# A change to a kernel

A Trainium2 kernel in raw Bass. Each change is traced through the code before it is run; then its result is given, and at the end why.

## The inputs

The reference program's inputs, by name, type and shape:

~~~text
x: float32 [128, 128, 512]
adj: float32 [128, 128, 128]
L0_gnn_W: float32 [512, 1024]
L1_gnn_W1: float32 [1024, 512]
L1_gnn_b1: float32 [1024]
L1_gnn_gamma: float32 [1024]
L1_gnn_beta: float32 [1024]
L1_gnn_W2: float32 [512, 1024]
L1_gnn_b2: float32 [512]
~~~

## The kernel

This version passes the check below. Parts that the changes do not touch are left out, as marked.

~~~python
from contextlib import ExitStack
import concourse.bass as bass
from concourse import mybir
P = 128
BANK = 512
ALU = mybir.AluOpType
ACT = mybir.ActivationFunctionType
F32 = mybir.dt.float32
F32R = mybir.dt.float32r
F16 = mybir.dt.float16
AX_X = mybir.AxisListType.X
DEG_EPS = 1e-6
LN_EPS = 1e-5
PART_SCALE = 256.0
TINY = 1.1754944e-38
def later(g, n):
    return not isinstance(g, int) or g >= n
def within(g, graphs):
    return not isinstance(g, int) or g < graphs
def loads(g, p):
    return (g - p) * 8 + 16
def two_layer_graph_kernel(nc, x_pair, adj_pair, W0T, W1T, b1, gamma_beta, W2T, b2, out):
    GRAPHS, NODES, D = out.shape
    DH = W1T.shape[1]
    KD = D // P
    KH = DH // P
    K0 = 2 * KD
    HALVES = DH // BANK
    ADJ_AHEAD, X_AHEAD = 4, 3
    assert NODES == P and x_pair.shape == (GRAPHS, P, 2 * D) and D == BANK and DH == 2 * BANK and GRAPHS % 2 == 0 and GRAPHS >= 8
    with ExitStack() as ctx:
        def sb(name, shape, dt=F32):
            return ctx.enter_context(nc.sbuf_tensor(name, shape, dt))
        def sem(name):
            return ctx.enter_context(nc.semaphore(name))
        w0_hi = sb("w0_hi", [P, K0, D], F32R)
        w0_lo = sb("w0_lo", [P, K0, D], F32R)
# ... lines 38 to 54 left out
        x_in = sb("x_in", [P, 2, 2 * D])
        adj_in = sb("adj_in", [P, 2, 2 * P])
        adj_norm = sb("adj_norm", [P, P])
        deg = sb("deg", [P, 3])
        adjT_norm = sb("adjT_norm", [P, P])
        incT = sb("incT", [P, P])
        count = sb("count", [P, 3])
        incT_be = sb("incT_be", [P, P + 2])
# ... lines 63 to 66 left out
        dn = sb("dn", [P, 2, 2])
        xT_hi = sb("xT_hi", [P, D], F32R)
        xT_lo = sb("xT_lo", [P, D], F32R)
        aggT_hi = sb("aggT_hi", [P, D], F32R)
        aggT_lo = sb("aggT_lo", [P, D], F32R)
        r0 = sb("r0", [P, D])
        x1 = sb("x1", [P, 2, D])
        x1_hi = sb("x1_hi", [P, D], F16)
# ... lines 75 to 98 left out
        def bank(name):
            return ctx.enter_context(nc.psum_tensor(name, [P, BANK], F32))
        l0_ps = bank("l0_ps")
        h_ps = [bank("h_ps0"), bank("h_ps1")]
        y_ps = bank("y_ps")
        adj_ps = bank("adj_ps")
        gx_ps = bank("gx_ps")
        gz_ps = [bank("gz_ps0"), bank("gz_ps1")]
        agg_ps = h_ps[0]
        PIECES = 4
        w0_loaded = [sem(f"w0_loaded{j}") for j in range(PIECES)]
        w1_loaded = [sem(f"w1_loaded{j}") for j in range(PIECES)]
        w2_loaded = [sem(f"w2_loaded{j}") for j in range(PIECES)]
        scales_loaded, bias_loaded = sem("scales_loaded"), sem("bias_loaded")
        consts, ident_made = sem("consts"), sem("ident_made")
        w_hi_done, w_lo_done = sem("w_hi_done"), sem("w_lo_done")
        v_multiplied, v_added = sem("v_multiplied"), sem("v_added")
        v_ready, v_copied = sem("v_ready"), sem("v_copied")
        x_loaded = [sem("x_loaded0"), sem("x_loaded1")]
# ... lines 118 to 120 left out
        adj_normed = sem("adj_normed")
        adj_transposed = sem("adj_transposed")
        inc_made, count_guarded, count_inverted = sem("inc_made"), sem("count_guarded"), sem("count_inverted")
        adjT_done, inc_be_done, w_col_done = sem("adjT_done"), sem("inc_be_done"), sem("w_col_done")
        xT_hi_done, xT_lo_done = sem("xT_hi_done"), sem("xT_lo_done")
        agg_ready, aggT_hi_done, aggT_lo_done = sem("agg_ready"), sem("aggT_hi_done"), sem("aggT_lo_done")
        G_ready, G_hi_done, G_lo_done, dsum_done = (
            sem("G_ready"), sem("G_hi_done"), sem("G_lo_done"), sem("dsum_done"))
        d_guarded, d_positive, d_inverted, dn_done, dq_done = (
            sem("d_guarded"), sem("d_positive"), sem("d_inverted"), sem("dn_done"), sem("dq_done"))
        l0_ready, r0_done, st0_done, mv0_done, sd0_done, rs0_done, x1_done = (
            sem("l0_ready"), sem("r0_done"), sem("st0_done"), sem("mv0_done"), sem("sd0_done"),
            sem("rs0_done"), sem("x1_done"))
# ... lines 134 to 136 left out
        h_biased = [sem("h_biased0"), sem("h_biased1")]
# ... lines 138 to 145 left out
        y_ready, r1_done, st1_done, mv1_done, sd1_done, rs1_done, nb1_done, y_done = (
            sem("y_ready"), sem("r1_done"), sem("st1_done"), sem("mv1_done"), sem("sd1_done"),
            sem("rs1_done"), sem("nb1_done"), sem("y_done"))
        parts = []
        for j in range(PIECES):
            ks = slice(j * K0 // PIECES, (j + 1) * K0 // PIECES)
            parts.append((stage_a[:, ks, :], w0_hi[:, ks, :], w0_lo[:, ks, :], None, w0_loaded[j]))
        for j in range(PIECES):
# ... lines 154 to 160 left out
        def _(sp):
            def load_adj(g, p):
                if later(g, 2):
                    sp.wait_ge(adj_normed, g - 1)
                    sp.wait_ge(inc_made, g - 1)
                    sp.wait_ge(w_col_done, g - 1)
                sp.dma_start(adj_in[:, p, :], adj_pair[g]).then_inc(adj_loaded[p], 16)
            def load_x(g, p):
                if later(g, 2):
                    sp.wait_ge(r0_done, g - 1)
                    sp.wait_ge(agg_ready, g - 1)
                    sp.wait_ge(xT_lo_done, g - 1)
                sp.dma_start(x_in[:, p, :], x_pair[g]).then_inc(x_loaded[p], 16)
            def store(g, p):
                sp.wait_ge(y_done, g + 1)
                sp.dma_start(out[g], y_out[:, p, :]).then_inc(stored[p], 16)
            def iteration(i, e):
                if within(i + ADJ_AHEAD, GRAPHS):
                    load_adj(i + ADJ_AHEAD, e)
                if within(i + X_AHEAD, GRAPHS):
                    load_x(i + X_AHEAD, 1 - e)
                store(i, e)
            load_adj(0, 0)
            load_x(0, 0)
            w0_dram = W0T.rearrange("(k p) n -> p k n", p=P)
            w1_dram = W1T.rearrange("(k p) n -> p k n", p=P)
            w2_dram = W2T.rearrange("(k p) n -> p k n", p=P)
            for j in range(PIECES):
                ks = slice(j * K0 // PIECES, (j + 1) * K0 // PIECES)
                sp.dma_start(stage_a[:, ks, :], w0_dram[:, ks, :]).then_inc(w0_loaded[j], 16)
            load_adj(1, 1)
            load_x(1, 1)
            for j in range(PIECES):
                ks = slice(j * KD // PIECES, (j + 1) * KD // PIECES)
                sp.dma_start(stage_b[:, ks, :], w1_dram[:, ks, :]).then_inc(w1_loaded[j], 16)
            for j in range(PIECES):
                sp.wait_ge(w_lo_done, j + 1)
                ks = slice(j * KH // PIECES, (j + 1) * KH // PIECES)
                sp.dma_start(stage_a[:, ks, :], w2_dram[:, ks, :]).then_inc(w2_loaded[j], 16)
            load_adj(2, 0)
            load_adj(3, 1)
# ... lines 202 to 207 left out
            for i in range(GRAPHS - ADJ_AHEAD - 2, GRAPHS):
                iteration(i, i % 2)
            sp.wait_ge(stored[0], 8 * GRAPHS)
            sp.wait_ge(stored[1], 8 * GRAPHS)
        @block.gpsimd
        def _(pool):
            nc.gpsimd.memset(ident[:, :], 0.0).then_inc(consts, 1)
            nc.gpsimd.memset(ones[:, :], 1.0).then_inc(consts, 1)
            nc.gpsimd.memset(eps_col[:, :], LN_EPS).then_inc(consts, 1)
# ... lines 217 to 242 left out
        def _(pe):
            def hi_passes(ps, hi, w_hi, w_lo, first):
                for k in range(len(w_hi)):
                    nc.tensor.matmul(ps[:, :], hi[:, k * P:(k + 1) * P], w_hi[k], start=(first and k == 0), stop=False)
                    nc.tensor.matmul(ps[:, :], hi[:, k * P:(k + 1) * P], w_lo[k], start=False, stop=False)
            def lo_passes(ps, lo, w_hi, last):
                for k in range(len(w_hi)):
                    done = nc.tensor.matmul(ps[:, :], lo[:, k * P:(k + 1) * P], w_hi[k], start=False,
                                            stop=(last and k == len(w_hi) - 1))
                return done
# ... lines 253 to 257 left out
            def lo_by_G(ps, lo, p):
                for k in range(BANK // P):
                    c = slice(k * P, (k + 1) * P)
                    done = nc.tensor.matmul(ps[:, c], lo[:, c], G_hi[:, p, :], start=False, stop=(k == BANK // P - 1))
                return done
            def transpose_adj(g):
                if later(g, 1):
                    pe.wait_ge(G_lo_done, g)
                    pe.wait_ge(dsum_done, g)
                pe.wait_ge(adj_normed, g + 1)
                nc.tensor.transpose(adj_ps[:, 0:P], adj_norm[:, :], ident[:, :]).then_inc(adj_transposed, 1)
            def aggregate_x(g, p):
                pe.wait_ge(x_loaded[p], loads(g, p))
                if later(g, 1):
                    pe.wait_ge(aggT_lo_done, g)
                if later(g, 2):
                    pe.wait_ge(h_biased[0], g - 1)
                pe.wait_ge(adjT_done, g + 1)
                for k in range(KD):
                    last = nc.tensor.matmul(agg_ps[:, k * P:(k + 1) * P], x_in[:, p, k * P:(k + 1) * P],
                                            adjT_norm[:, :], start=True, stop=True)
                last.then_inc(agg_ready, 1)
            def make_G(g):
                pe.wait_ge(adjT_done, g + 1)
                pe.wait_ge(w_col_done, g + 1)
                pe.wait_ge(inc_be_done, g + 1)
                nc.tensor.matmul(adj_ps[:, 0:P + 2], incT[:, :], incT_be[:, :], start=True, stop=True).then_inc(
                    G_ready, 1)
            def layer0(g):
                if later(g, 1):
                    pe.wait_ge(r0_done, g)
                else:
                    pe.wait_ge(w_lo_done, W1_AT // 2)
                pe.wait_ge(xT_hi_done, g + 1)
                hi_passes(l0_ps, xT_hi, [w0_hi[:, k, :] for k in range(KD)], [w0_lo[:, k, :] for k in range(KD)], True)
                if not later(g, 1):
                    pe.wait_ge(w_lo_done, W1_AT)
                pe.wait_ge(aggT_hi_done, g + 1)
                hi_passes(l0_ps, aggT_hi, [w0_hi[:, k, :] for k in range(KD, K0)],
                          [w0_lo[:, k, :] for k in range(KD, K0)], False)
                pe.wait_ge(xT_lo_done, g + 1)
                lo_passes(l0_ps, xT_lo, [w0_hi[:, k, :] for k in range(KD)], False)
                pe.wait_ge(aggT_lo_done, g + 1)
                lo_passes(l0_ps, aggT_lo, [w0_hi[:, k, :] for k in range(KD, K0)], True).then_inc(l0_ready, 1)
            def aggregate_x1(g, p):
                if later(g, 1):
                    pe.wait_ge(gxT_lo_done, g)
                if isinstance(g, int) and g == 1:
                    pe.wait_ge(v_copied, 1)
                pe.wait_ge(G_lo_done, g + 1)
                pe.wait_ge(x1_hi_done, g + 1)
                hi_by_G(gx_ps, x1_hi, p)
                pe.wait_ge(x1_lo_done, g + 1)
                lo_by_G(gx_ps, x1_lo, p).then_inc(gx_ready, 1)
            def layer1_w1(g):
                if within(g + 1, GRAPHS):
                    pe.wait_ge(aggT_lo_done, g + 2)
                for n in range(HALVES):
                    if later(g, 1):
                        pe.wait_ge(h_biased[n], g)
                    else:
                        pe.wait_ge(w_lo_done, W2_AT)
                    if n == 0:
                        pe.wait_ge(gxT_hi_done, g + 1)
                    cols = slice(n * BANK, (n + 1) * BANK)
                    hi_passes(h_ps[n], gxT_hi, [w1_hi[:, k, cols] for k in range(KD)],
                              [w1_lo[:, k, cols] for k in range(KD)], True)
                    if n == 0:
                        pe.wait_ge(gxT_lo_done, g + 1)
                    lo_passes(h_ps[n], gxT_lo, [w1_hi[:, k, cols] for k in range(KD)], True).then_inc(h_ready[n], 1)
            def aggregate_z(g, p):
                for n in range(2):
# ... lines 330 to 341 left out
            def layer1_w2(g):
                if later(g, 1):
                    pe.wait_ge(r1_done, g)
                else:
                    pe.wait_ge(w_lo_done, len(parts))
                for n in range(2):
                    ks = range(n * KH // 2, (n + 1) * KH // 2)
# ... lines 349 to 353 left out
            def layer1_w2_rest(g):
                pe.wait_ge(gzT_lo_done[1], g + 1)
                lo_passes(y_ps, gzT_lo[:, BANK:DH], [w2_hi[:, k, :] for k in range(KH // 2, KH)], True).then_inc(
                    y_ready, 1)
            pe.wait_ge(ident_made, 1)
            transpose_adj(0)
            aggregate_x(0, 0)
            make_G(0)
            transpose_adj(1)
            layer0(0)
            aggregate_x(1, 1)
            make_G(1)
            transpose_adj(2)
            aggregate_x1(0, 0)
            layer1_w1(0)
            def iteration(i, e):
                if within(i + 1, GRAPHS):
                    layer0(i + 1)
                if within(i + 2, GRAPHS):
                    aggregate_x(i + 2, e)
                aggregate_z(i, e)
                if within(i + 2, GRAPHS):
                    make_G(i + 2)
                if not later(i, 1):
                    spread_v()
                layer1_w2(i)
                if within(i + 1, GRAPHS):
                    aggregate_x1(i + 1, 1 - e)
                layer1_w2_rest(i)
                if within(i + 3, GRAPHS):
                    transpose_adj(i + 3)
                if within(i + 1, GRAPHS):
                    layer1_w1(i + 1)
            iteration(0, 0)
# ... lines 388 to 394 left out
        def _(act):
            def relu(g, n):
                act.wait_ge(h_biased[n], g + 1)
                c = slice(n * BANK, (n + 1) * BANK)
                nc.scalar.activation(h[:, c], h[:, c], ACT.Relu).then_inc(h_relued[n], 1)
            def root_h(g):
                act.wait_ge(mvh_done, g + 1)
                if later(g, 1):
                    act.wait_ge(nbh_done, g)
                    act.wait_ge(z_done, g * 2)
                nc.scalar.activation(sdh[:, 0:1], mvh[:, 1:2], ACT.Sqrt, bias=eps_scaled[:, :],
                                     scale=PART_SCALE ** -2).then_inc(sdh_done, 1)
# ... lines 407 to 414 left out
            def gzT_high(g):
                for n in range(2):
                    act.wait_ge(gz_ready[n], g + 1)
                    if later(g, 1):
                        act.wait_ge(y_ready, g)
                    c = slice(n * BANK, (n + 1) * BANK)
                    nc.scalar.activation(gzT_hi[:, c], gz_ps[n][:, :], ACT.Identity).then_inc(gzT_hi_done[n], 1)
            def root0(g):
                act.wait_ge(mv0_done, g + 1)
                nc.scalar.activation(sd0[:, 0:1], mv0[:, 1:2], ACT.Sqrt, bias=eps_col[:, :]).then_inc(sd0_done, 1)
            def x1_high(g, p):
                act.wait_ge(x1_done, g + 1)
                if later(g, 1):
                    act.wait_ge(gx_ready, g)
                nc.scalar.activation(x1_hi[:, :], x1[:, p, :], ACT.Identity, scale=PART_SCALE).then_inc(x1_hi_done, 1)
            def G_high(g, p):
                act.wait_ge(G_ready, g + 1)
                if later(g, 2):
                    act.wait_ge(gz_ready[1], g - 1)
                nc.scalar.activation(G_hi[:, p, :], adj_ps[:, 0:P], ACT.Identity, scale=PART_SCALE).then_inc(
                    G_hi_done, 1)
            def adjT_copy(g):
                act.wait_ge(adj_transposed, g + 1)
                if later(g, 1):
                    act.wait_ge(agg_ready, g)
                nc.scalar.activation(adjT_norm[:, :], adj_ps[:, 0:P], ACT.Identity).then_inc(adjT_done, 1)
            def xT_high(g, p):
                act.wait_ge(x_loaded[p], loads(g, p))
                if later(g, 1):
                    act.wait_ge(l0_ready, g)
                nc.scalar.activation(xT_hi[:, :], x_in[:, p, D:2 * D], ACT.Identity).then_inc(xT_hi_done, 1)
            def gxT_high(g):
                act.wait_ge(gx_ready, g + 1)
                if later(g, 1):
                    act.wait_ge(h_ready[1], g)
                nc.scalar.activation(gxT_hi[:, :], gx_ps[:, :], ACT.Identity).then_inc(gxT_hi_done, 1)
            def aggT_high(g):
                act.wait_ge(agg_ready, g + 1)
                if later(g, 1):
                    act.wait_ge(l0_ready, g)
                nc.scalar.activation(aggT_hi[:, :], agg_ps[:, :], ACT.Identity).then_inc(aggT_hi_done, 1)
            def root1(g):
                act.wait_ge(mv1_done, g + 1)
                nc.scalar.activation(sd1[:, 0:1], mv1[:, 1:2], ACT.Sqrt, bias=eps_col[:, :]).then_inc(sd1_done, 1)
            def normalise_out(g, p):
                act.wait_ge(nb1_done, g + 1)
                if later(g, 2):
                    act.wait_ge(stored[p], loads(g, p) - 16)
                nc.scalar.activation(y_out[:, p, :], r1[:, :], ACT.Identity, bias=nb1[:, :], scale=sd1[:, 1:2]).then_inc(
                    y_done, 1)
            def weights_high(first, end):
                for n in range(first, end):
                    source, hi, _, k, loaded = parts[n]
                    act.wait_ge(loaded, 16)
                    if n == W2_AT:
                        act.wait_ge(scales_loaded, 16)
                    if k is None:
                        nc.scalar.activation(hi, source, ACT.Identity).then_inc(w_hi_done, 1)
                    else:
                        nc.scalar.activation(hi, source, ACT.Identity, scale=scales[:, 0, k:k + 1]).then_inc(w_hi_done, 1)
            act.wait_ge(consts, 5)
            nc.scalar.activation(root_warm[:, :], eps_col[:, :], ACT.Sqrt)
            adjT_copy(0)
            xT_high(0, 0)
            weights_high(0, 1)
            G_high(0, 0)
            aggT_high(0)
            weights_high(1, W1_AT)
            adjT_copy(1)
            weights_high(W1_AT, W1_AT + 2)
            aggT_high(1)
            root0(0)
            xT_high(1, 1)
            x1_high(0, 0)
            G_high(1, 1)
            adjT_copy(2)
            weights_high(W1_AT + 2, W2_AT)
            gxT_high(0)
            weights_high(W2_AT, len(parts))
            relu(0, 0)
            def iteration(i, e):
                root_h(i)
                z_high(i)
                if within(i + 2, GRAPHS):
                    aggT_high(i + 2)
                gzT_high(i)
                if within(i + 2, GRAPHS):
                    xT_high(i + 2, e)
                if within(i + 1, GRAPHS):
                    root0(i + 1)
                if within(i + 2, GRAPHS):
                    G_high(i + 2, e)
                if within(i + 1, GRAPHS):
                    x1_high(i + 1, 1 - e)
                    gxT_high(i + 1)
                if within(i + 3, GRAPHS):
                    adjT_copy(i + 3)
                if within(i + 1, GRAPHS):
                    relu(i + 1, 0)
                root1(i)
                normalise_out(i, e)
# ... lines 516 to 523 left out
        def _(dve):
            def sum_adj(g, p):
                dve.wait_ge(adj_loaded[p], loads(g, p))
                nc.vector.reduce_sum(deg[:, 0:1], adj_in[:, p, 0:P], axis=AX_X).then_inc(deg_summed, 1)
            def invert_deg(g, h_stats=None):
                dve.wait_ge(deg_summed, g + 1)
                if h_stats is not None:
                    dve.wait_ge(sth_done, h_stats * 2 + 2)
                nc.vector.tensor_scalar_max(deg[:, 1:2], deg[:, 0:1], DEG_EPS).then_inc(deg_guarded, 1)
                if h_stats is not None:
                    aggregate_h()
                dve.wait_ge(deg_guarded, g + 1)
                nc.vector.reciprocal(deg[:, 2:3], deg[:, 1:2]).then_inc(deg_inverted, 1)
            def scale_adj(g, p):
                if later(g, 1):
                    dve.wait_ge(adj_transposed, g)
                dve.wait_ge(deg_inverted, g + 1)
                nc.vector.tensor_scalar_mul(adj_norm[:, :], adj_in[:, p, 0:P], deg[:, 2:3]).then_inc(adj_normed, 1)
            def incidence(g, p, stats1=None):
                dve.wait_ge(adj_loaded[p], loads(g, p))
                if later(g, 1):
                    dve.wait_ge(G_ready, g)
                if stats1 is not None:
                    dve.wait_ge(st1_done, stats1 + 1)
                nc.vector.tensor_scalar(incT[:, :], adj_in[:, p, P:2 * P], 0.0, 0.0, ALU.not_equal, ALU.add,
                                        accum_out=count[:, 0:1]).then_inc(inc_made, 1)
                if stats1 is not None:
                    aggregate1()
                nc.vector.tensor_copy(incT_be[:, P:P + 1], adj_in[:, p, P:P + 1]).then_inc(w_col_done, 1)
                dve.wait_ge(inc_made, g + 1)
                nc.vector.tensor_scalar_max(count[:, 1:2], count[:, 0:1], 1.0).then_inc(count_guarded, 1)
                dve.wait_ge(count_guarded, g + 1)
                nc.vector.reciprocal(count[:, 2:3], count[:, 1:2]).then_inc(count_inverted, 1)
                dve.wait_ge(count_inverted, g + 1)
                nc.vector.tensor_scalar_mul(incT_be[:, 0:P], incT[:, :], count[:, 2:3]).then_inc(inc_be_done, 1)
            def copy_G(g, p):
                dve.wait_ge(G_hi_done, g + 1)
                if later(g, 2):
                    dve.wait_ge(gz_ready[1], g - 1)
                nc.vector.scalar_tensor_tensor(out=G_lo[:, p, :], in0=adj_ps[:, 0:P], scalar=PART_SCALE,
                                               in1=G_hi[:, p, :], op0=ALU.mult, op1=ALU.subtract).then_inc(
                    G_lo_done, 1)
                if later(g, 1):
                    dve.wait_ge(dq_done, g)
                nc.vector.tensor_copy(dsum[:, :], adj_ps[:, P:P + 2]).then_inc(dsum_done, 1)
            def degrees(g, p):
                dve.wait_ge(dsum_done, g + 1)
                nc.vector.tensor_scalar_max(dcol[:, 0:1], dsum[:, 0:1], TINY).then_inc(d_guarded, 1)
                nc.vector.tensor_scalar(dcol[:, 1:2], dsum[:, 0:1], 0.0, PART_SCALE ** -2, ALU.is_gt,
                                        ALU.mult).then_inc(d_positive, 1)
                dve.wait_ge(d_guarded, g + 1)
                nc.vector.reciprocal(dcol[:, 2:3], dcol[:, 0:1]).then_inc(d_inverted, 1)
                dve.wait_ge(d_positive, g + 1)
                dve.wait_ge(d_inverted, g + 1)
                nc.vector.tensor_tensor(dn[:, p, 0:1], dcol[:, 1:2], dcol[:, 2:3], ALU.mult).then_inc(dn_done, 1)
                dve.wait_ge(dn_done, g + 1)
                nc.vector.scalar_tensor_tensor(out=dn[:, p, 1:2], in0=dn[:, p, 0:1], scalar=PART_SCALE ** 2,
                                               in1=dsum[:, 1:2], op0=ALU.mult, op1=ALU.mult).then_inc(dq_done, 1)
            def xT_low(g, p):
                dve.wait_ge(xT_hi_done, g + 1)
                nc.vector.tensor_tensor(xT_lo[:, :], x_in[:, p, D:2 * D], xT_hi[:, :].bitcast(F32), ALU.subtract).then_inc(
                    xT_lo_done, 1)
            def aggT_low(g, stats0=None):
                dve.wait_ge(aggT_hi_done, g + 1)
                if stats0 is not None:
                    dve.wait_ge(st0_done, stats0 + 1)
                nc.vector.tensor_tensor(aggT_lo[:, :], agg_ps[:, :], aggT_hi[:, :].bitcast(F32),
                                        ALU.subtract).then_inc(aggT_lo_done, 1)
                if stats0 is not None:
                    aggregate0()
            def gxT_low(g):
                dve.wait_ge(gxT_hi_done, g + 1)
                nc.vector.tensor_tensor(gxT_lo[:, :], gx_ps[:, :], gxT_hi[:, :].bitcast(F32),
                                        ALU.subtract).then_inc(gxT_lo_done, 1)
            def gzT_low(g):
                for n in range(2):
                    dve.wait_ge(gzT_hi_done[n], g + 1)
                    c = slice(n * BANK, (n + 1) * BANK)
                    nc.vector.tensor_tensor(gzT_lo[:, c], gz_ps[n][:, :], gzT_hi[:, c].bitcast(F32),
                                            ALU.subtract).then_inc(gzT_lo_done[n], 1)
            def residual0(g, p):
                dve.wait_ge(l0_ready, g + 1)
                if later(g, 1):
                    dve.wait_ge(x1_done, g)
                nc.vector.scalar_tensor_tensor(out=r0[:, :], in0=l0_ps[:, :], scalar=0.0, in1=x_in[:, p, 0:D],
                                               op0=ALU.max, op1=ALU.add).then_inc(r0_done, 1)
                dve.wait_ge(r0_done, g + 1)
                nc.vector.bn_stats(st0[:, :], r0[:, :]).then_inc(st0_done, 1)
            def aggregate0():
                nc.vector.bn_aggr(mv0[:, :], st0[:, :]).then_inc(mv0_done, 1)
            def normalise_x1(g, p):
# ... lines 615 to 619 left out
                nc.vector.tensor_scalar(x1[:, p, :], r0[:, :], mv0[:, 0:1], sd0[:, 1:2], ALU.subtract,
                                        ALU.mult).then_inc(x1_done, 1)
            def x1_low(g, p):
                dve.wait_ge(x1_hi_done, g + 1)
                nc.vector.scalar_tensor_tensor(out=x1_lo[:, :], in0=x1[:, p, :], scalar=PART_SCALE, in1=x1_hi[:, :],
                                               op0=ALU.mult, op1=ALU.subtract).then_inc(x1_lo_done, 1)
            def z_low(g):
                for n in range(2):
                    c = slice(n * BANK, (n + 1) * BANK)
                    if later(g, 1):
                        dve.wait_ge(z_lo_done, g * 2)
                    dve.wait_ge(rsh_done, g + 1)
                    nc.vector.tensor_scalar(z[:, c], h[:, c], mvh[:, 0:1], sdh[:, 1:2], ALU.subtract,
                                            ALU.mult).then_inc(z_done, 1)
                for n in range(2):
                    c = slice(n * BANK, (n + 1) * BANK)
                    dve.wait_ge(z_done, g * 2 + 2)
                    dve.wait_ge(z_hi_done, g * 2 + (n + 1))
                    nc.vector.tensor_tensor(z_lo[:, c], z[:, c], z_hi[:, c], ALU.subtract).then_inc(z_lo_done, 1)
            def bias_h(g, p, n):
                dve.wait_ge(h_ready[n], g + 1)
                dve.wait_ge(dn_done, g + 1)
                if later(g, 1):
                    dve.wait_ge(z_hi_done, g * 2)
                    dve.wait_ge(z_done, g * 2)
                c = slice(n * BANK, (n + 1) * BANK)
                nc.vector.scalar_tensor_tensor(out=h[:, c], in0=h_ps[n][:, :], scalar=dn[:, p, 0:1], in1=b1_all[:, c],
                                               op0=ALU.mult, op1=ALU.add).then_inc(h_biased[n], 1)
            def relu1(g):
                dve.wait_ge(h_biased[1], g + 1)
                nc.vector.tensor_scalar_max(h[:, BANK:DH], h[:, BANK:DH], 0.0).then_inc(h_relued[1], 1)
            def stats_h(g, n):
                dve.wait_ge(h_relued[n], g + 1)
                nc.vector.bn_stats(sth[:, n, :], h[:, n * BANK:(n + 1) * BANK]).then_inc(sth_done, 1)
            def aggregate_h():
                nc.vector.bn_aggr(mvh[:, :], sth[:, :, :].rearrange("p a b -> p (a b)")).then_inc(mvh_done, 1)
            def scales_h(g):
                dve.wait_ge(sdh_done, g + 1)
                nc.vector.reciprocal(sdh[:, 1:2], sdh[:, 0:1]).then_inc(rsh_done, 1)
                dve.wait_ge(rsh_done, g + 1)
                nc.vector.scalar_tensor_tensor(out=nbh[:, :], in0=mvh[:, 0:1], scalar=-1.0, in1=sdh[:, 1:2],
                                               op0=ALU.mult, op1=ALU.mult).then_inc(nbh_done, 1)
# ... lines 662 to 684 left out
            def scales1(g):
                dve.wait_ge(sd1_done, g + 1)
                nc.vector.reciprocal(sd1[:, 1:2], sd1[:, 0:1]).then_inc(rs1_done, 1)
                dve.wait_ge(rs1_done, g + 1)
                nc.vector.scalar_tensor_tensor(out=nb1[:, :], in0=mv1[:, 0:1], scalar=-1.0, in1=sd1[:, 1:2],
                                               op0=ALU.mult, op1=ALU.mult).then_inc(nb1_done, 1)
            def weights_low(first, end):
                for n in range(first, end):
                    source, hi, lo, k, _ = parts[n]
                    dve.wait_ge(w_hi_done, n + 1)
                    if k is None:
                        nc.vector.tensor_tensor(lo, source, hi.bitcast(F32), ALU.subtract).then_inc(w_lo_done, 1)
                    else:
                        nc.vector.scalar_tensor_tensor(out=lo, in0=source, scalar=scales[:, 0, k:k + 1],
                                                       in1=hi.bitcast(F32), op0=ALU.mult,
                                                       op1=ALU.subtract).then_inc(w_lo_done, 1)
            sum_adj(0, 0)
            invert_deg(0)
            scale_adj(0, 0)
            dve.wait_ge(consts, 5)
            incidence(0, 0)
            xT_low(0, 0)
            weights_low(0, 1)
            copy_G(0, 0)
            aggT_low(0)
            weights_low(1, W1_AT)
            sum_adj(1, 1)
            invert_deg(1)
            scale_adj(1, 1)
            incidence(1, 1)
            degrees(0, 0)
            weights_low(W1_AT, W1_AT + 2)
            residual0(0, 0)
            aggT_low(1, stats0=0)
            normalise_x1(0, 0)
            xT_low(1, 1)
            x1_low(0, 0)
            copy_G(1, 1)
            sum_adj(2, 0)
            invert_deg(2)
            scale_adj(2, 0)
            weights_low(W1_AT + 2, W2_AT)
            gxT_low(0)
            incidence(2, 0)
            degrees(1, 1)
            weights_low(W2_AT, W2_AT + KH // 2)
            dve.wait_ge(bias_loaded, 32)
            bias_h(0, 0, 0)
            sum_adj(3, 1)
            weights_low(W2_AT + KH // 2, len(parts))
            stats_h(0, 0)
            def iteration(i, e):
                bias_h(i, e, 1)
                relu1(i)
                stats_h(i, 1)
                if within(i + 3, GRAPHS):
                    invert_deg(i + 3, h_stats=i)
                else:
                    dve.wait_ge(sth_done, i * 2 + 2)
                    aggregate_h()
                scales_h(i)
                z_low(i)
                if within(i + 1, GRAPHS):
                    residual0(i + 1, 1 - e)
                if within(i + 2, GRAPHS):
                    aggT_low(i + 2, stats0=i + 1)
                elif within(i + 1, GRAPHS):
                    dve.wait_ge(st0_done, i + 2)
                    aggregate0()
                gzT_low(i)
                if not later(i, 1):
                    dve.wait_ge(v_ready, 1)
                    nc.vector.tensor_copy(v_all[:, :], gx_ps[:, :]).then_inc(v_copied, 1)
                if within(i + 1, GRAPHS):
                    normalise_x1(i + 1, 1 - e)
                if within(i + 2, GRAPHS):
                    xT_low(i + 2, e)
                if within(i + 1, GRAPHS):
                    x1_low(i + 1, 1 - e)
                if within(i + 2, GRAPHS):
                    copy_G(i + 2, e)
                if within(i + 3, GRAPHS):
                    scale_adj(i + 3, 1 - e)
                if not later(i, 1):
                    dve.wait_ge(v_copied, 1)
                base(i, e)
                if within(i + 1, GRAPHS):
                    gxT_low(i + 1)
                residual1(i, e)
                if within(i + 2, GRAPHS):
                    degrees(i + 2, e)
                if within(i + 1, GRAPHS):
                    bias_h(i + 1, 1 - e, 0)
                if within(i + 3, GRAPHS):
                    incidence(i + 3, 1 - e, stats1=i)
                else:
                    dve.wait_ge(st1_done, i + 1)
                    aggregate1()
                if within(i + 1, GRAPHS):
                    stats_h(i + 1, 0)
                scales1(i)
                if within(i + 4, GRAPHS):
                    sum_adj(i + 4, e)
            iteration(0, 0)
            iteration(1, 1)
            with dve.Fori(2, GRAPHS - 4, 2) as i:
# ... lines 791 to 794 left out
def kernel(**inputs):
# ... lines 796 to 814 left out
    for name, a in laid_out.items():
        a = np.ascontiguousarray(a)
        arrays[f"in_{name}"] = a
        args.append(nc.dram_tensor(f"in_{name}", a.shape, mybir.dt.from_np(a.dtype), kind="ExternalInput").ap())
    out = nc.dram_tensor("out_0", x.shape, F32, kind="ExternalOutput").ap()
# ... lines 820 to 823 left out
~~~

## The check

Each version is built for the chip and then run in the instruction-level simulator with its race detector on. The run must end, and the outputs must be finite and agree with the reference within bounds. A version can fail by a data race, a semaphore race, a deadlock, NaN or inf, wrong values, a read of memory that it has not written, or a refusal by the build. The simulator fills memory that was never written with NaN and refuses most reads of bytes that still belong to an earlier tile.

## Change 1, to the kernel above

~~~diff
--- before.py
+++ after.py
@@ -56,7 +56,8 @@
         adj_in = sb("adj_in", [P, 2, 2 * P])
         adj_norm = sb("adj_norm", [P, P])
         deg = sb("deg", [P, 3])
-        adjT_norm = sb("adjT_norm", [P, P])
+        adjT_hi = sb("adjT_hi", [P, P], F32R)
+        adjT_lo = sb("adjT_lo", [P, P], F32R)
         incT = sb("incT", [P, P])
         count = sb("count", [P, 3])
         incT_be = sb("incT_be", [P, P + 2])
@@ -67,8 +68,8 @@
         dn = sb("dn", [P, 2, 2])
         xT_hi = sb("xT_hi", [P, D], F32R)
         xT_lo = sb("xT_lo", [P, D], F32R)
-        aggT_hi = sb("aggT_hi", [P, D], F32R)
-        aggT_lo = sb("aggT_lo", [P, D], F32R)
+        xw_hi = sb("xw_hi", [P, D], F32R)
+        xw_lo = sb("xw_lo", [P, D], F32R)
         r0 = sb("r0", [P, D])
         x1 = sb("x1", [P, 2, D])
         x1_hi = sb("x1_hi", [P, D], F16)
@@ -104,7 +105,7 @@
         adj_ps = bank("adj_ps")
         gx_ps = bank("gx_ps")
         gz_ps = [bank("gz_ps0"), bank("gz_ps1")]
-        agg_ps = h_ps[0]
+        xw_ps = h_ps[0]
         PIECES = 4
         w0_loaded = [sem(f"w0_loaded{j}") for j in range(PIECES)]
         w1_loaded = [sem(f"w1_loaded{j}") for j in range(PIECES)]
@@ -121,9 +122,10 @@
         adj_normed = sem("adj_normed")
         adj_transposed = sem("adj_transposed")
         inc_made, count_guarded, count_inverted = sem("inc_made"), sem("count_guarded"), sem("count_inverted")
-        adjT_done, inc_be_done, w_col_done = sem("adjT_done"), sem("inc_be_done"), sem("w_col_done")
+        adjT_hi_done, adjT_lo_done = sem("adjT_hi_done"), sem("adjT_lo_done")
+        inc_be_done, w_col_done = sem("inc_be_done"), sem("w_col_done")
         xT_hi_done, xT_lo_done = sem("xT_hi_done"), sem("xT_lo_done")
-        agg_ready, aggT_hi_done, aggT_lo_done = sem("agg_ready"), sem("aggT_hi_done"), sem("aggT_lo_done")
+        xw_ready, xw_hi_done, xw_lo_done = sem("xw_ready"), sem("xw_hi_done"), sem("xw_lo_done")
         G_ready, G_hi_done, G_lo_done, dsum_done = (
             sem("G_ready"), sem("G_hi_done"), sem("G_lo_done"), sem("dsum_done"))
         d_guarded, d_positive, d_inverted, dn_done, dq_done = (
@@ -146,8 +148,9 @@
         y_ready, r1_done, st1_done, mv1_done, sd1_done, rs1_done, nb1_done, y_done = (
             sem("y_ready"), sem("r1_done"), sem("st1_done"), sem("mv1_done"), sem("sd1_done"),
             sem("rs1_done"), sem("nb1_done"), sem("y_done"))
+        W0_ORDER = [2, 3, 0, 1]
         parts = []
-        for j in range(PIECES):
+        for j in W0_ORDER:
             ks = slice(j * K0 // PIECES, (j + 1) * K0 // PIECES)
             parts.append((stage_a[:, ks, :], w0_hi[:, ks, :], w0_lo[:, ks, :], None, w0_loaded[j]))
         for j in range(PIECES):
@@ -168,7 +171,6 @@
             def load_x(g, p):
                 if later(g, 2):
                     sp.wait_ge(r0_done, g - 1)
-                    sp.wait_ge(agg_ready, g - 1)
                     sp.wait_ge(xT_lo_done, g - 1)
                 sp.dma_start(x_in[:, p, :], x_pair[g]).then_inc(x_loaded[p], 16)
             def store(g, p):
@@ -185,7 +187,7 @@
             w0_dram = W0T.rearrange("(k p) n -> p k n", p=P)
             w1_dram = W1T.rearrange("(k p) n -> p k n", p=P)
             w2_dram = W2T.rearrange("(k p) n -> p k n", p=P)
-            for j in range(PIECES):
+            for j in W0_ORDER:
                 ks = slice(j * K0 // PIECES, (j + 1) * K0 // PIECES)
                 sp.dma_start(stage_a[:, ks, :], w0_dram[:, ks, :]).then_inc(w0_loaded[j], 16)
             load_adj(1, 1)
@@ -194,7 +196,7 @@
                 ks = slice(j * KD // PIECES, (j + 1) * KD // PIECES)
                 sp.dma_start(stage_b[:, ks, :], w1_dram[:, ks, :]).then_inc(w1_loaded[j], 16)
             for j in range(PIECES):
-                sp.wait_ge(w_lo_done, j + 1)
+                sp.wait_ge(w_lo_done, W0_ORDER.index(j) + 1)
                 ks = slice(j * KH // PIECES, (j + 1) * KH // PIECES)
                 sp.dma_start(stage_a[:, ks, :], w2_dram[:, ks, :]).then_inc(w2_loaded[j], 16)
             load_adj(2, 0)
@@ -261,44 +263,39 @@
                     done = nc.tensor.matmul(ps[:, c], lo[:, c], G_hi[:, p, :], start=False, stop=(k == BANK // P - 1))
                 return done
             def transpose_adj(g):
-                if later(g, 1):
-                    pe.wait_ge(G_lo_done, g)
-                    pe.wait_ge(dsum_done, g)
+                pe.wait_ge(G_lo_done, g + 1)
+                pe.wait_ge(dsum_done, g + 1)
                 pe.wait_ge(adj_normed, g + 1)
                 nc.tensor.transpose(adj_ps[:, 0:P], adj_norm[:, :], ident[:, :]).then_inc(adj_transposed, 1)
-            def aggregate_x(g, p):
-                pe.wait_ge(x_loaded[p], loads(g, p))
-                if later(g, 1):
-                    pe.wait_ge(aggT_lo_done, g)
-                if later(g, 2):
-                    pe.wait_ge(h_biased[0], g - 1)
-                pe.wait_ge(adjT_done, g + 1)
-                for k in range(KD):
-                    last = nc.tensor.matmul(agg_ps[:, k * P:(k + 1) * P], x_in[:, p, k * P:(k + 1) * P],
-                                            adjT_norm[:, :], start=True, stop=True)
-                last.then_inc(agg_ready, 1)
             def make_G(g):
-                pe.wait_ge(adjT_done, g + 1)
+                if later(g, 1):
+                    pe.wait_ge(adjT_lo_done, g)
                 pe.wait_ge(w_col_done, g + 1)
                 pe.wait_ge(inc_be_done, g + 1)
                 nc.tensor.matmul(adj_ps[:, 0:P + 2], incT[:, :], incT_be[:, :], start=True, stop=True).then_inc(
                     G_ready, 1)
             def layer0(g):
-                if later(g, 1):
-                    pe.wait_ge(r0_done, g)
+                a, b = range(KD), range(KD, K0)
+                if later(g, 1):
+                    pe.wait_ge(h_biased[0], g)
                 else:
                     pe.wait_ge(w_lo_done, W1_AT // 2)
                 pe.wait_ge(xT_hi_done, g + 1)
-                hi_passes(l0_ps, xT_hi, [w0_hi[:, k, :] for k in range(KD)], [w0_lo[:, k, :] for k in range(KD)], True)
-                if not later(g, 1):
+                hi_passes(xw_ps, xT_hi, [w0_hi[:, k, :] for k in b], [w0_lo[:, k, :] for k in b], True)
+                pe.wait_ge(xT_lo_done, g + 1)
+                lo_passes(xw_ps, xT_lo, [w0_hi[:, k, :] for k in b], True).then_inc(xw_ready, 1)
+                if later(g, 1):
+                    pe.wait_ge(r0_done, g)
+                else:
                     pe.wait_ge(w_lo_done, W1_AT)
-                pe.wait_ge(aggT_hi_done, g + 1)
-                hi_passes(l0_ps, aggT_hi, [w0_hi[:, k, :] for k in range(KD, K0)],
-                          [w0_lo[:, k, :] for k in range(KD, K0)], False)
-                pe.wait_ge(xT_lo_done, g + 1)
-                lo_passes(l0_ps, xT_lo, [w0_hi[:, k, :] for k in range(KD)], False)
-                pe.wait_ge(aggT_lo_done, g + 1)
-                lo_passes(l0_ps, aggT_lo, [w0_hi[:, k, :] for k in range(KD, K0)], True).then_inc(l0_ready, 1)
+                hi_passes(l0_ps, xT_hi, [w0_hi[:, k, :] for k in a], [w0_lo[:, k, :] for k in a], True)
+                lo_passes(l0_ps, xT_lo, [w0_hi[:, k, :] for k in a], False)
+                pe.wait_ge(adjT_lo_done, g + 1)
+                pe.wait_ge(xw_hi_done, g + 1)
+                nc.tensor.matmul(l0_ps[:, :], adjT_hi[:, :], xw_hi[:, :], start=False, stop=False)
+                nc.tensor.matmul(l0_ps[:, :], adjT_lo[:, :], xw_hi[:, :], start=False, stop=False)
+                pe.wait_ge(xw_lo_done, g + 1)
+                nc.tensor.matmul(l0_ps[:, :], adjT_hi[:, :], xw_lo[:, :], start=False, stop=True).then_inc(l0_ready, 1)
             def aggregate_x1(g, p):
                 if later(g, 1):
                     pe.wait_ge(gxT_lo_done, g)
@@ -310,8 +307,7 @@
                 pe.wait_ge(x1_lo_done, g + 1)
                 lo_by_G(gx_ps, x1_lo, p).then_inc(gx_ready, 1)
             def layer1_w1(g):
-                if within(g + 1, GRAPHS):
-                    pe.wait_ge(aggT_lo_done, g + 2)
+                pe.wait_ge(xw_lo_done, g + 1)
                 for n in range(HALVES):
                     if later(g, 1):
                         pe.wait_ge(h_biased[n], g)
@@ -356,21 +352,16 @@
                 lo_passes(y_ps, gzT_lo[:, BANK:DH], [w2_hi[:, k, :] for k in range(KH // 2, KH)], True).then_inc(
                     y_ready, 1)
             pe.wait_ge(ident_made, 1)
+            make_G(0)
             transpose_adj(0)
-            aggregate_x(0, 0)
-            make_G(0)
+            layer0(0)
+            make_G(1)
             transpose_adj(1)
-            layer0(0)
-            aggregate_x(1, 1)
-            make_G(1)
-            transpose_adj(2)
             aggregate_x1(0, 0)
             layer1_w1(0)
             def iteration(i, e):
                 if within(i + 1, GRAPHS):
                     layer0(i + 1)
-                if within(i + 2, GRAPHS):
-                    aggregate_x(i + 2, e)
                 aggregate_z(i, e)
                 if within(i + 2, GRAPHS):
                     make_G(i + 2)
@@ -380,8 +371,8 @@
                 if within(i + 1, GRAPHS):
                     aggregate_x1(i + 1, 1 - e)
                 layer1_w2_rest(i)
-                if within(i + 3, GRAPHS):
-                    transpose_adj(i + 3)
+                if within(i + 2, GRAPHS):
+                    transpose_adj(i + 2)
                 if within(i + 1, GRAPHS):
                     layer1_w1(i + 1)
             iteration(0, 0)
@@ -433,11 +424,11 @@
                     act.wait_ge(gz_ready[1], g - 1)
                 nc.scalar.activation(G_hi[:, p, :], adj_ps[:, 0:P], ACT.Identity, scale=PART_SCALE).then_inc(
                     G_hi_done, 1)
-            def adjT_copy(g):
+            def adjT_high(g):
                 act.wait_ge(adj_transposed, g + 1)
                 if later(g, 1):
-                    act.wait_ge(agg_ready, g)
-                nc.scalar.activation(adjT_norm[:, :], adj_ps[:, 0:P], ACT.Identity).then_inc(adjT_done, 1)
+                    act.wait_ge(l0_ready, g)
+                nc.scalar.activation(adjT_hi[:, :], adj_ps[:, 0:P], ACT.Identity).then_inc(adjT_hi_done, 1)
             def xT_high(g, p):
                 act.wait_ge(x_loaded[p], loads(g, p))
                 if later(g, 1):
@@ -448,11 +439,11 @@
                 if later(g, 1):
                     act.wait_ge(h_ready[1], g)
                 nc.scalar.activation(gxT_hi[:, :], gx_ps[:, :], ACT.Identity).then_inc(gxT_hi_done, 1)
-            def aggT_high(g):
-                act.wait_ge(agg_ready, g + 1)
+            def xw_high(g):
+                act.wait_ge(xw_ready, g + 1)
                 if later(g, 1):
                     act.wait_ge(l0_ready, g)
-                nc.scalar.activation(aggT_hi[:, :], agg_ps[:, :], ACT.Identity).then_inc(aggT_hi_done, 1)
+                nc.scalar.activation(xw_hi[:, :], xw_ps[:, :], ACT.Identity).then_inc(xw_hi_done, 1)
             def root1(g):
                 act.wait_ge(mv1_done, g + 1)
                 nc.scalar.activation(sd1[:, 0:1], mv1[:, 1:2], ACT.Sqrt, bias=eps_col[:, :]).then_inc(sd1_done, 1)
@@ -474,29 +465,27 @@
                         nc.scalar.activation(hi, source, ACT.Identity, scale=scales[:, 0, k:k + 1]).then_inc(w_hi_done, 1)
             act.wait_ge(consts, 5)
             nc.scalar.activation(root_warm[:, :], eps_col[:, :], ACT.Sqrt)
-            adjT_copy(0)
             xT_high(0, 0)
+            G_high(0, 0)
             weights_high(0, 1)
-            G_high(0, 0)
-            aggT_high(0)
+            adjT_high(0)
             weights_high(1, W1_AT)
-            adjT_copy(1)
+            xw_high(0)
             weights_high(W1_AT, W1_AT + 2)
-            aggT_high(1)
+            G_high(1, 1)
             root0(0)
+            x1_high(0, 0)
             xT_high(1, 1)
-            x1_high(0, 0)
-            G_high(1, 1)
-            adjT_copy(2)
+            adjT_high(1)
             weights_high(W1_AT + 2, W2_AT)
             gxT_high(0)
             weights_high(W2_AT, len(parts))
             relu(0, 0)
             def iteration(i, e):
+                if within(i + 1, GRAPHS):
+                    xw_high(i + 1)
                 root_h(i)
                 z_high(i)
-                if within(i + 2, GRAPHS):
-                    aggT_high(i + 2)
                 gzT_high(i)
                 if within(i + 2, GRAPHS):
                     xT_high(i + 2, e)
@@ -507,8 +496,8 @@
                 if within(i + 1, GRAPHS):
                     x1_high(i + 1, 1 - e)
                     gxT_high(i + 1)
-                if within(i + 3, GRAPHS):
-                    adjT_copy(i + 3)
+                if within(i + 2, GRAPHS):
+                    adjT_high(i + 2)
                 if within(i + 1, GRAPHS):
                     relu(i + 1, 0)
                 root1(i)
@@ -583,24 +572,28 @@
                 dve.wait_ge(xT_hi_done, g + 1)
                 nc.vector.tensor_tensor(xT_lo[:, :], x_in[:, p, D:2 * D], xT_hi[:, :].bitcast(F32), ALU.subtract).then_inc(
                     xT_lo_done, 1)
-            def aggT_low(g, stats0=None):
-                dve.wait_ge(aggT_hi_done, g + 1)
-                if stats0 is not None:
-                    dve.wait_ge(st0_done, stats0 + 1)
-                nc.vector.tensor_tensor(aggT_lo[:, :], agg_ps[:, :], aggT_hi[:, :].bitcast(F32),
-                                        ALU.subtract).then_inc(aggT_lo_done, 1)
-                if stats0 is not None:
-                    aggregate0()
+            def xw_low(g):
+                dve.wait_ge(xw_hi_done, g + 1)
+                nc.vector.tensor_tensor(xw_lo[:, :], xw_ps[:, :], xw_hi[:, :].bitcast(F32), ALU.subtract).then_inc(
+                    xw_lo_done, 1)
+            def adjT_low(g):
+                dve.wait_ge(adjT_hi_done, g + 1)
+                nc.vector.tensor_tensor(adjT_lo[:, :], adj_ps[:, 0:P], adjT_hi[:, :].bitcast(F32),
+                                        ALU.subtract).then_inc(adjT_lo_done, 1)
             def gxT_low(g):
                 dve.wait_ge(gxT_hi_done, g + 1)
                 nc.vector.tensor_tensor(gxT_lo[:, :], gx_ps[:, :], gxT_hi[:, :].bitcast(F32),
                                         ALU.subtract).then_inc(gxT_lo_done, 1)
-            def gzT_low(g):
+            def gzT_low(g, stats0=None):
                 for n in range(2):
                     dve.wait_ge(gzT_hi_done[n], g + 1)
+                    if stats0 is not None and n == 0:
+                        dve.wait_ge(st0_done, stats0 + 1)
                     c = slice(n * BANK, (n + 1) * BANK)
                     nc.vector.tensor_tensor(gzT_lo[:, c], gz_ps[n][:, :], gzT_hi[:, c].bitcast(F32),
                                             ALU.subtract).then_inc(gzT_lo_done[n], 1)
+                    if stats0 is not None and n == 0:
+                        aggregate0()
             def residual0(g, p):
                 dve.wait_ge(l0_ready, g + 1)
                 if later(g, 1):
@@ -623,7 +616,7 @@
                 dve.wait_ge(x1_hi_done, g + 1)
                 nc.vector.scalar_tensor_tensor(out=x1_lo[:, :], in0=x1[:, p, :], scalar=PART_SCALE, in1=x1_hi[:, :],
                                                op0=ALU.mult, op1=ALU.subtract).then_inc(x1_lo_done, 1)
-            def z_low(g):
+            def z_full(g):
                 for n in range(2):
                     c = slice(n * BANK, (n + 1) * BANK)
                     if later(g, 1):
@@ -631,6 +624,7 @@
                     dve.wait_ge(rsh_done, g + 1)
                     nc.vector.tensor_scalar(z[:, c], h[:, c], mvh[:, 0:1], sdh[:, 1:2], ALU.subtract,
                                             ALU.mult).then_inc(z_done, 1)
+            def z_low(g):
                 for n in range(2):
                     c = slice(n * BANK, (n + 1) * BANK)
                     dve.wait_ge(z_done, g * 2 + 2)
@@ -698,31 +692,31 @@
                         nc.vector.scalar_tensor_tensor(out=lo, in0=source, scalar=scales[:, 0, k:k + 1],
                                                        in1=hi.bitcast(F32), op0=ALU.mult,
                                                        op1=ALU.subtract).then_inc(w_lo_done, 1)
+            dve.wait_ge(consts, 5)
+            incidence(0, 0)
             sum_adj(0, 0)
             invert_deg(0)
             scale_adj(0, 0)
-            dve.wait_ge(consts, 5)
-            incidence(0, 0)
             xT_low(0, 0)
+            copy_G(0, 0)
             weights_low(0, 1)
-            copy_G(0, 0)
-            aggT_low(0)
+            adjT_low(0)
             weights_low(1, W1_AT)
+            incidence(1, 1)
             sum_adj(1, 1)
             invert_deg(1)
             scale_adj(1, 1)
-            incidence(1, 1)
+            xw_low(0)
             degrees(0, 0)
             weights_low(W1_AT, W1_AT + 2)
+            copy_G(1, 1)
             residual0(0, 0)
-            aggT_low(1, stats0=0)
+            dve.wait_ge(st0_done, 1)
+            aggregate0()
+            adjT_low(1)
             normalise_x1(0, 0)
+            x1_low(0, 0)
             xT_low(1, 1)
-            x1_low(0, 0)
-            copy_G(1, 1)
-            sum_adj(2, 0)
-            invert_deg(2)
-            scale_adj(2, 0)
             weights_low(W1_AT + 2, W2_AT)
             gxT_low(0)
             incidence(2, 0)
@@ -730,28 +724,28 @@
             weights_low(W2_AT, W2_AT + KH // 2)
             dve.wait_ge(bias_loaded, 32)
             bias_h(0, 0, 0)
-            sum_adj(3, 1)
+            sum_adj(2, 0)
             weights_low(W2_AT + KH // 2, len(parts))
             stats_h(0, 0)
             def iteration(i, e):
                 bias_h(i, e, 1)
                 relu1(i)
                 stats_h(i, 1)
-                if within(i + 3, GRAPHS):
-                    invert_deg(i + 3, h_stats=i)
+                if within(i + 2, GRAPHS):
+                    invert_deg(i + 2, h_stats=i)
                 else:
                     dve.wait_ge(sth_done, i * 2 + 2)
                     aggregate_h()
                 scales_h(i)
+                z_full(i)
+                if within(i + 1, GRAPHS):
+                    xw_low(i + 1)
                 z_low(i)
                 if within(i + 1, GRAPHS):
                     residual0(i + 1, 1 - e)
-                if within(i + 2, GRAPHS):
-                    aggT_low(i + 2, stats0=i + 1)
-                elif within(i + 1, GRAPHS):
-                    dve.wait_ge(st0_done, i + 2)
-                    aggregate0()
-                gzT_low(i)
+                    gzT_low(i, stats0=i + 1)
+                else:
+                    gzT_low(i)
                 if not later(i, 1):
                     dve.wait_ge(v_ready, 1)
                     nc.vector.tensor_copy(v_all[:, :], gx_ps[:, :]).then_inc(v_copied, 1)
@@ -763,8 +757,7 @@
                     x1_low(i + 1, 1 - e)
                 if within(i + 2, GRAPHS):
                     copy_G(i + 2, e)
-                if within(i + 3, GRAPHS):
-                    scale_adj(i + 3, 1 - e)
+                    scale_adj(i + 2, e)
                 if not later(i, 1):
                     dve.wait_ge(v_copied, 1)
                 base(i, e)
@@ -772,6 +765,7 @@
                     gxT_low(i + 1)
                 residual1(i, e)
                 if within(i + 2, GRAPHS):
+                    adjT_low(i + 2)
                     degrees(i + 2, e)
                 if within(i + 1, GRAPHS):
                     bias_h(i + 1, 1 - e, 0)
@@ -783,8 +777,8 @@
                 if within(i + 1, GRAPHS):
                     stats_h(i + 1, 0)
                 scales1(i)
-                if within(i + 4, GRAPHS):
-                    sum_adj(i + 4, e)
+                if within(i + 3, GRAPHS):
+                    sum_adj(i + 3, 1 - e)
             iteration(0, 0)
             iteration(1, 1)
             with dve.Fori(2, GRAPHS - 4, 2) as i:
~~~

### Trace

1. Hunks in order.
- Buffers: `adjT_norm` becomes `adjT_hi`/`adjT_lo` [128,128] F32R. `aggT_hi`/`aggT_lo` become `xw_hi`/`xw_lo`, and `agg_ps` becomes `xw_ps = h_ps[0]`.
- Semaphores: `adjT_done` splits into `adjT_hi_done`/`adjT_lo_done`; the agg trio becomes the xw trio.
- `W0_ORDER = [2, 3, 0, 1]` drives `parts`, the W0 loads and the W2 reload wait.
- `load_x` drops the `agg_ready` wait.
- PE: `transpose_adj` now follows `make_G`, `aggregate_x` is gone, `layer0` computes xw first and then multiplies by adjT, and `layer1_w1` waits `xw_lo_done`. The prologue and iteration orders change.
- ACT: `adjT_high`, `xw_high`, a new prologue order, and `xw_high(i + 1)` heading the iteration.
- DVE: `xw_low`, `adjT_low`, `gzT_low(stats0)`, `z_full` split from `z_low`, a new prologue, and the degree work one graph later.

2. Algebra. Before, `agg_ps` chunk k = x_k.T @ adjT, i.e. (adj x).T, then times W0's second half. Now `xw_ps` = x @ W0[k = 4..7], and `l0_ps` gains `adjT.T @ xw` = adj @ (x W0b). This is the same product reassociated. The terms hi·hi, lo·hi and hi·lo are kept and lo·lo dropped, as in the other splits. Operands are F32R on both sides, with 512 fp32 output columns, one bank. The values hold.

3. Do the W0 pieces match their waits? K0 = 8, two k per piece. Parts 0 and 1 are pieces 2 and 3, k = 4..7. `layer0(0)` waits `w_lo_done` >= `W1_AT // 2` = 2 (four W0 parts come first) and reads range b = 4..7. It then waits 4 before range a. For the W2 reload, j = 0 waits 3, j = 1 waits 4, j = 2 waits 1, j = 3 waits 2, each the count at which that piece's low split is finished. `W0_ORDER.index(j) + 1` closes it.

4. Is x_in overwritten early? PE no longer reads x_in. ACT and DVE readers finish before `xT_lo_done`, the residual reader before `r0_done`, and `load_x` still waits both. Dropping `agg_ready` loses nothing.

5. Bank `adj_ps`. `make_G(1)` waits `adjT_lo_done` >= 1, and `adjT_low(0)` waits `adjT_hi_done` first, so both readers of transpose 0 are finished. `transpose_adj(0)` waits `G_lo_done` >= 1 and `dsum_done` >= 1, covering G_high, G_lo and the dsum copy. ACT and DVE reads of the bank are chained by the hi semaphores. A collision, which the Trainium skill's PSUM page says the hardware does not arbitrate, is excluded here.

6. Bank `h_ps[0]`. `layer0(1)` waits `h_biased[0]` >= 1, so graph 0's h has been read. `layer1_w1(0)` waits `xw_lo_done` >= 1, so xw of graph 0 has been read. In a middle trip i = 4, `layer0(5)` waits `h_biased[0]` >= 5, given by `bias_h(4, ., 0)` in DVE trip 3. The reuse is ordered.

7. WAR on `xw_hi`: `xw_high(g)` waits `l0_ready` g. `adjT_high(g)` waits the same, and each lo write follows its hi. Clean.

8. Can the prologue run? Follow the three queues from the start.
- PE `make_G(0)` runs after DVE `incidence(0, 0)`, whose preceding `consts` wait also covers the Pool constants.
- ACT `xT_high(0, 0)`, `G_high(0, 0)` and `weights_high(0, 1)` run. DVE scales adj 0, does `xT_low(0)`, `copy_G(0)`, `weights_low(0, 1)`.
- PE `transpose_adj(0)`, ACT `adjT_high(0)` (`adjT_hi_done` = 1), DVE `adjT_low(0)`, weights to 4. PE puts xw out, ACT `xw_high(0)`.
- DVE `incidence(1, 1)` has `G_ready` = 1; sum, invert, and `scale_adj(1)` with `adj_transposed` = 1. `xw_low(0)` follows, and PE finishes `layer0(0)`, `l0_ready` = 1.
- ACT `weights_high(4, 6)`; DVE `degrees(0, 0)`, `weights_low(4, 6)`.
- PE `make_G(1)`; ACT `G_high(1, 1)`; DVE `copy_G(1, 1)` with `dq_done` = 1. PE `transpose_adj(1)` issues.
- DVE `residual0(0, 0)`, `wait_ge(st0_done, 1)`, `aggregate0()`: `mv0_done` = 1. ACT `root0(0)`: `sd0_done` = 1.

9. What do the two queues hold next? ACT: `x1_high(0, 0)`, `xT_high(1, 1)`, `adjT_high(1)`. DVE: `adjT_low(1)`, `normalise_x1(0, 0)`, `x1_low(0, 0)`, `xT_low(1, 1)`.
- ACT's `x1_high(0, 0)` executes `act.wait_ge(x1_done, g + 1)`, x1_done >= 1. The value is 0, because its increment is on the `tensor_scalar` closing `normalise_x1`, `.then_inc(x1_done, 1)`, behind `adjT_low(1)` on DVE.
- DVE's `adjT_low(1)` executes `dve.wait_ge(adjT_hi_done, g + 1)`, adjT_hi_done >= 2. The value is 1, because the second increment is in `adjT_high(1)`, behind `x1_high(0, 0)` on ACT.
Each engine's queue is in order, so ACT waits for DVE and DVE for ACT.

10. Could another increment break the cycle? `adjT_hi_done` is incremented only in `adjT_high`, on ACT. `x1_done` is incremented in `normalise_x1`; lines 615 to 619 are left out, but they belong to that same function, which DVE has not reached. PE moves on to `aggregate_x1(0, 0)`, which waits `x1_hi_done` >= 1, and stops too. SP's remaining loads produce neither semaphore. In the old order DVE's `aggT_low(1)` needed only `aggT_high(1)`, which stood before `x1_high(0, 0)`; the new `adjT_high(1)` stands after it. The cycle is complete.

11. Steady state, briefly. ACT trip i does `x1_high(i + 1)`, `gxT_high`, then `adjT_high(i + 2)`. DVE does `normalise_x1`, `x1_low`, `copy_G`, `scale_adj(i + 2)`, `gxT_low(i + 1)`, then `adjT_low(i + 2)`. These agree; only the prologue is crossed. `gzT_low(i, stats0)` gives `mv0_done` after `gzT_hi_done[0]`, which precedes `root0(i + 1)` on ACT. `adj_in` reloads for graph i + 4 wait `adj_normed` >= i + 3, given in DVE trip i.

12. Weighing. Hidden parts of z_high and normalise_x1 cannot supply the missing counts. The buffers, banks and arithmetic traced are ordered, so no race is foreseen before the stop. The crossed prologue order of `adjT_low(1)`/`normalise_x1(0, 0)` against `x1_high(0, 0)`/`adjT_high(1)` binds on every schedule. The forecast is a deadlock before the first output is stored.

Verdict before the run: it deadlocks (chance of passing: 2 in 100).

### Result

The version deadlocked.

~~~text
DeadlockException: Deadlock detected!
simulate(): machine quiescent with 38 timeline(s) still parked — deadlock:
  core 0 I-1471: parked on SemWait { wait: SyncWait { sync_type: semaphore, id: 160, ant_name: Some("x1_done"), wait_mode: sem_ge_imm, wait_value: Some(1), wait_reg: None }, receive_overhead_ns: 8 }
  core 0 I-1906: parked on SemWait { wait: SyncWait { sync_type: semaphore, id: 136, ant_name: Some("adjT_hi_done"), wait_mode: sem_ge_imm, wait_value: Some(2), wait_reg: None }, receive_overhead_ns: 7 }
  core 0 I-2804: parked on SemWait { wait: SyncWait { sync_type: semaphore, id: 96, ant_name: Some("barrier_Pool_Activation_PE_DVE_SP_gather"), wait_mode: sem_ge_imm, wait_value: Some(4), wait_reg: None }, receive_overhead_ns: 8 }
[cut]
~~~

## Trying a fix

Step 9 found this: the message's x1_done >= 1 is ACT's x1_high(0, 0), and adjT_hi_done >= 2 is DVE's adjT_low(1). The list is cut. The DVE order must match ACT's; moving one reader behind xT_low(1, 1) does that without delaying x1_high(0, 0).

~~~diff
--- before.py
+++ after.py
@@ -714,8 +714,8 @@
             dve.wait_ge(st0_done, 1)
             aggregate0()
-            adjT_low(1)
             normalise_x1(0, 0)
             x1_low(0, 0)
             xT_low(1, 1)
+            adjT_low(1)
             weights_low(W1_AT + 2, W2_AT)
             gxT_low(0)
~~~

Both queues now take x1, xT and adjT of the prologue in one order, and adjT_high(1) needs only adj_transposed >= 2 and l0_ready >= 1, both given earlier. make_G(2) still waits adjT_lo_done >= 2 before it overwrites adj_ps, and layer0(1) waits the same count. No count changes. The remaining risk is a fault in the steady state or a left-out line that the early stop hid; the printed trips look consistent. Chance of passing: 88 in 100.

The patched version passed the check.

The run confirms that the reordered prologue ends with outputs in bounds; the patched version was not run on a chip. The patch cures the fault and keeps the whole change. It gives up the early place of `adjT_low(1)`, which now stands behind `normalise_x1(0, 0)`, `x1_low(0, 0)` and `xT_low(1, 1)`. The sentence in the try that the DVE order must match ACT's is too strict: by the printed waits, `adjT_low(1)` need only stand behind `normalise_x1(0, 0)`, since that gives `x1_high(0, 0)` its count (not run). Another place to mend is ScalarE's prologue, with `adjT_high(1)` moved ahead of `x1_high(0, 0)` (not run).

## Why change 1 failed

The deciding rule is that an instruction behind an unmet wait on its own queue does not run. The Trainium skill's PSUM page states strict FIFO for ScalarE and VectorE, and the cyclic waits are in the code, so a chip would hang too (not run). Before the change, `aggT_high(1)` stood before `x1_high(0, 0)`, which made `aggT_low(1, stats0=0)` safe ahead of `normalise_x1(0, 0)`.

The trace in hindsight. The forecast was right, and by the true cause. Step 9 decided it by setting the two queues side by side, and step 10 excluded another source for either semaphore.

One statement is false. Step 10: "DVE's `aggT_low(1)` needed only `aggT_high(1)`". With `stats0=0` it also waits `st0_done` >= 1, which VectorE's own `residual0(0, 0)` had already supplied, so the conclusion stands.

Step 10 also leans on left-out lines of `normalise_x1`. The message supports it, as `x1_done` never reached 1. The patched version supports step 11's claim that only the prologue is crossed, since the loop is unchanged. Its pass also agrees with the arithmetic and the orderings in steps 2 to 7, but settles nothing on a chip.

To carry over. When a change reorders an unrolled prologue on two in-order engines, list both call sequences side by side and check that each pair handing results to one another appears in a compatible order, even where the steady loop agrees.
